# A change to a kernel

A Trainium2 kernel in raw Bass. Each change is traced through the code before it is run; then its result is given, and at the end why.

## The inputs

The reference program's inputs, by name, type and shape:

~~~text
r_dense_features: float32 [2048, 128]
ids: int32 [2048, 26]
tbl_0: float32 [12500, 128]
tbl_1: float32 [12500, 128]
tbl_2: float32 [1250, 128]
tbl_3: float32 [125000, 128]
tbl_4: float32 [1000, 128]
tbl_5: float32 [1000, 128]
tbl_6: float32 [1000, 128]
tbl_7: float32 [1250, 128]
tbl_8: float32 [1000, 128]
tbl_9: float32 [1000, 128]
tbl_10: float32 [1000, 128]
tbl_11: float32 [1000, 128]
tbl_12: float32 [1250, 128]
tbl_13: float32 [12500, 128]
tbl_14: float32 [1000, 128]
tbl_15: float32 [1250, 128]
tbl_16: float32 [1000, 128]
tbl_17: float32 [1250, 128]
tbl_18: float32 [1000, 128]
tbl_19: float32 [1000, 128]
tbl_20: float32 [12500, 128]
tbl_21: float32 [1000, 128]
tbl_22: float32 [12500, 128]
tbl_23: float32 [1250, 128]
tbl_24: float32 [12500, 128]
tbl_25: float32 [1250, 128]
W_top1: float32 [479, 512]
b_top1: float32 [512]
W_top2: float32 [512, 256]
b_top2: float32 [256]
W_top3: float32 [256, 1]
~~~

## The kernel

This version passes the check below. Lines that stand in the diff are not repeated here, as marked.

~~~python
from contextlib import ExitStack
import concourse.bass as bass
from concourse import mybir
F32 = mybir.dt.float32
F32R = mybir.dt.float32r
U32 = mybir.dt.uint32
I32 = mybir.dt.int32
ACT = mybir.ActivationFunctionType
ALU = mybir.AluOpType
P = 128
NT = 26
# ... lines 12 to 19 stand in the diff
TPP = 2
CW = TPP * P
STEPS = 8
H = STEPS // TPP
GQ = TPP * Q // STEPS
TG = 4
NK = (NF - 1) // 2
ROW = NF - 1
KT = 3
# ... lines 29 to 43 stand in the diff
    sizes = [n // parts + (j < n % parts) for j in range(parts)]
# ... lines 45 to 88 stand in the diff
            ("weigh", u), ("mlp3", u)]
def dlrm_tower(nc, dense, dense_cols, ids, ids_rows, ids_rows_extra, gathered, picked, w1_pairs, w1_dense, b1, w2, b2, w3, z_dram,
               out):
    B, D = dense.shape
    TILES = B // P
    NP = TILES // TPP
    N1 = w1_dense.shape[1]
    N2 = w2.shape[1]
    M1 = N1 // P
    M2 = N2 // P
    V = picked[0].shape[0]
    VC = 8
# ... lines 101 to 126 stand in the diff
        def psum(name, shape):
            return ctx.enter_context(nc.psum_tensor(name, shape, F32))
        def sem(name):
            return ctx.enter_context(nc.semaphore(name))
        ident = sb("ident", [P, P])
        idx = sb("idx", [P, TILES, NT], U32)
        x = sb("x", [P, XR, TG, D])
        with nc.sbuf_tensor("arrived", [P, OH + EXTRA, TD], F32) as arrived:
            pass
        table_lo = sb("table_lo", [P, OH, TD], F32R)
        w1_lo = sb("w1_lo", [P, KT + 1, N1], F32R)
        zt_lo = sb("zt_lo", [P, KT + 1, CW], F32R)
        table_hi = sb("table_hi", [P, OH, TD], F32R)
        w1_hi = sb("w1_hi", [P, KT + 1, N1], F32R)
# ... lines 141 to 147 stand in the diff
        w2_sb = sb("w2_sb", [P, M1, N2])
        w3_sb = sb("w3_sb", [P, M2])
        b1_sb = sb("b1_sb", [P, M1])
        b2_sb = sb("b2_sb", [P, M2])
        h12 = sb("h12", [P, M1 + M2, CW])
        h2w = sb("h2w", [P, CW])
        ones = sb("ones", [P, 1])
        y_sb = sb("y_sb", [1, 2, CW])
# ... lines 156 to 166 stand in the diff
            ks = slice(half * (KT + 1) // 2, (half + 1) * (KT + 1) // 2)
            high.append(w1_hi[0:VP, ks].rearrange("p k n -> p (k n)"))
            low.append(w1_lo[0:VP, ks].rearrange("p k n -> p (k n)"))
        high.append(zt_hi[0:VP].rearrange("p k n -> p (k n)"))
# ... lines 171 to 182 stand in the diff
        row_id_ready = sem("row_id_ready")
        raw_loaded = [sem(f"raw_loaded{i}") for i in range(OH + EXTRA)]
        high_ready = sem("high_ready")
        low_ready = sem("low_ready")
        w1_loaded = sem("w1_loaded")
# ... lines 188 to 194 stand in the diff
        dense_moved = sem("dense_moved")
# ... lines 196 to 216 stand in the diff
            def load_table(k):
                for first, end in LOADS:
                    sp.dma_start(raws[k][first:end], picked[k].rearrange("(p c) d -> p (c d)", c=VC)[first:end])\
                        .then_inc(raw_loaded[k], 16)
            def store_z(t):
                sp.wait_ge(dots_moved[0], (t + 1) * (H // 2))
                sp.wait_ge(dots_moved[1], (t + 1) * (H // 2))
                if t >= 2:
                    sp.wait_ge(zt_loaded[t % 2], (t // 2) * 16 * (KT + 1))
                for s in range(S):
                    sp.dma_start(zd[t % 2, 0:NF * ROW, s].rearrange("(f g) q -> f g q", f=NF),
                                 zs[NF * s:NF * s + NF, t % 2, s % PLANES, 0:ROW, :])\
                        .then_inc(z_stored[t % 2], 16)
# ... lines 230 to 240 stand in the diff
                    n = min(FPK, ROW - FPK * k)
                    first = FPK * k * NF + 1
                    rows = lines[first:first + n * NF].rearrange("(f g) b -> f g b", f=n)[:, 0:NK]
                    sp.dma_start(zt[u][0:n * NK, k, tl * P:(tl + 1) * P], rows).then_inc(zt_loaded[tl], 16)
                n = ROW - FPK * (KT - 1)
# ... lines 246 to 252 stand in the diff
            sp.dma_start(w2_sb[:], w2.rearrange("(k p) n -> p k n", p=P)).then_inc(weights_loaded, 16)
            with nc.allow_non_contiguous_dma(reason="a few hundred words, once"):
# ... lines 255 to 261 stand in the diff
                u, tl = divmod(t, TPP)
                store_z(t)
                if tl == 0 and u >= 2:
                    store_y(u - 2)
                load_z(t)
            store_z(TILES - 2)
            store_y(NP - 3)
            load_z(TILES - 2)
            store_z(TILES - 1)
            load_z(TILES - 1)
            store_y(NP - 2)
            store_y(NP - 1)
            for stored in y_stored:
                sp.wait_ge(stored, NP // 2 * 16)
        @block.gpsimd
        def _(pool):
            nc.gpsimd.iota(row_id[:], pattern=[[1, VC]], base=0, channel_multiplier=VC,
                           allow_small_or_imprecise_dtypes=True).then_inc(row_id_ready, 1)
            nc.gpsimd.memset(ident[:], 0.0).then_inc(ident_zeroed, 1)
            nc.gpsimd.memset(ones[:], 1.0).then_inc(ones_ready, 1)
            pool.wait_ge(ident_zeroed, 1)
            nc.gpsimd.affine_select(out=ident[:], in_=ident[:], compare_op=ALU.not_equal, fill=1.0, base=0,
                                    pattern=[[-1, P]], channel_multiplier=1).then_inc(ident_ready, 1)
# ... lines 285 to 291 stand in the diff
                    pool.indirect_dma_start(
                        x[:, n % XR, i, :], None, table,
                        bass.IndirectOffsetOnAxis(ap=idx[:, v * TPP + tl, f:f + 1], axis=0))\
# ... lines 295 to 328 stand in the diff
                    pe.wait_ge(dots_moved[k % 2], u * H + k // 2)
                for q in range(GQ):
                    four = xt[:, u % 2, (k * GQ + q) * S:(k * GQ + q + 1) * S, :].rearrange("p s f -> p (s f)")
                    mm = nc.tensor.matmul(ps_g[0:S * NF, k % 2, q, 0:S * NF], four, four, start=True, stop=True)
                mm.then_inc(dots_ready, 1)
            def mlp1(u):
                pe.wait_ge(zt_ready, u + 1)
                if u == 0:
# ... lines 337 to 345 stand in the diff
                        cols = zt_hl[u][z][0:rows, k, :]
                        if k < KT:
                            cols = cols.rearrange("p (t s q) -> p s t q", t=TPP, s=S)
# ... lines 349 to 372 stand in the diff
        @block.scalar
        def _(act):
            def load_dense(v):
                if v >= DN:
                    act.wait_ge(zt_ready, v - DN + 1)
                act.dma_start(dn[:, v % DN, :], dense_cols[v]).then_inc(dense_loaded[v % DN], 16)
            def load_ids_b(v, h):
                ks = slice(*OH_HALVES[h])
# ... lines 381 to 412 stand in the diff
                t = u * TPP + tl
                if g == 0 and t >= 2:
                    act.wait_ge(z_stored[t % 2], (t // 2) * 16 * S)
                for s, first, end in PIECES:
                    rows = slice(first, end)
                    last = nc.scalar.copy(zs[rows, t % 2, s % PLANES, :, g * GQ:(g + 1) * GQ],
                                          ps_g[rows, k % 2, :, s * NF:(s + 1) * NF].rearrange("p q g -> p g q"))
                last.then_inc(dots_moved[0], 1)
            def move_w1():
                act.wait_ge(w1_loaded, 32)
                nc.scalar.copy(w1_hi[0:KP, 0:KT, :], w1_raw[0:KP, 0:KT, :]).then_inc(w1_high_ready, 1)
                nc.scalar.copy(w1_hi[:, KT, :], w1_raw[:, KT, :]).then_inc(w1_high_ready, 1)
            def move_mlp1(u):
# ... lines 426 to 477 stand in the diff
            def move_dots(u, k):
                dve.wait_ge(dots_ready, u * STEPS + k + 1)
                tl, g = divmod(k, H)
                t = u * TPP + tl
                if g == 1 and t >= 2:
                    dve.wait_ge(z_stored[t % 2], (t // 2) * 16 * S)
                for s, first, end in PIECES:
                    rows = slice(first, end)
                    last = nc.vector.tensor_copy(zs[rows, t % 2, s % PLANES, :, g * GQ:(g + 1) * GQ],
                                                 ps_g[rows, k % 2, :, s * NF:(s + 1) * NF]
                                                 .rearrange("p q g -> p g q"))
                last.then_inc(dots_moved[1], 1)
            def split_w1():
                dve.wait_ge(w1_high_ready, 1)
                nc.vector.tensor_tensor(out=w1_lo[0:KP, 0:KT, :], in0=w1_raw[0:KP, 0:KT, :],
                                        in1=w1_hi[0:KP, 0:KT, :].bitcast(F32), op=ALU.subtract).then_inc(w1_ready, 1)
                dve.wait_ge(w1_high_ready, 2)
                nc.vector.tensor_tensor(out=w1_lo[:, KT, :], in0=w1_raw[:, KT, :],
                                        in1=w1_hi[:, KT, :].bitcast(F32), op=ALU.subtract).then_inc(w1_ready, 1)
# ... lines 497 to 503 stand in the diff
                    dve.wait_ge(loaded, (u + 1) * (16 * (KT + 1)))
                nc.vector.tensor_copy(hi[0:KP, 0:KT, :], zt[u][0:KP, 0:KT, :]).then_inc(zt_high_ready, 1)
                dve.wait_ge(zt_high_ready, 2 * u + 1)
                nc.vector.tensor_tensor(out=lo[:, KT, :], in0=dn[:, u % DN, :], in1=hi[:, KT, :].bitcast(F32),
                                        op=ALU.subtract)
                dve.wait_ge(zt_high_ready, 2 * u + 2)
                nc.vector.tensor_tensor(out=lo[0:KP, 0:KT, :], in0=zt[u][0:KP, 0:KT, :],
# ... lines 511 to 530 stand in the diff
                    serve[work[0]](*work[1:])
def kernel(**inputs):
    import numpy as _np
    import concourse.bacc as _bacc
    from concourse import mybir as _mybir
    from concourse.bass_utils import run_bass_kernel_spmd as _run
    nc = _bacc.Bacc("TRN2", target_bir_lowering=False, num_devices=1, dynamic_dma_scratch_size=8192)
    ids = _np.asarray(inputs["ids"])
    dense = _np.asarray(inputs["r_dense_features"])
    w1 = _np.asarray(inputs["W_top1"])
    B = ids.shape[0]
    tiles = B // P
    pairs = tiles // TPP
    rows = [inputs[f"tbl_{f}"].shape[0] for f in range(NT)]
    smallest = [f for f in range(NT) if rows[f] == min(rows)]
    picked = smallest[-OH:]
    extra = smallest[-OH - EXTRA:-OH]
    gathered = [f for f in range(NT) if f not in picked + extra] + extra[::-1]
    feature = [0] + [1 + t for t in gathered + picked]
    row = {}
    for i in range(NF):
        for j in range(i + 1, NF):
            row[i, j] = row[j, i] = len(row) // 2
    pair_of = [(f, f + k) if f + k < ROW else (f + 1, f + k - ROW) for f in range(NF - 1) for k in range(1, NK + 1)]
    pair_of += [(NF - 1, k) for k in range(NF - 1 - NK, NF - 1)]
    order = _np.array([row[feature[f], feature[g]] for f, g in pair_of])
    given = {f"tbl_{f}": _np.asarray(inputs[f"tbl_{f}"]) for f in range(NT)}
    given.update({name: _np.asarray(inputs[name]) for name in ["b_top1", "W_top2", "b_top2", "W_top3"]})
    given["dense"] = dense
    given["ids"] = ids
    given["w1_pairs"] = w1[order]
    given["w1_dense"] = w1[len(row) // 2:]
    given["dense_cols"] = dense.reshape(Q, S, pairs, TPP, -1).transpose(2, 4, 1, 3, 0).reshape(pairs, -1, CW)
    given["ids_rows"] = ids[:, picked].reshape(P, pairs, TPP, OH).transpose(1, 3, 2, 0).reshape(pairs, OH, CW)
    given["ids_rows_extra"] = ids[:, extra].reshape(P, pairs, TPP, EXTRA).transpose(1, 3, 2, 0)[:EARLY]\
        .reshape(EARLY, EXTRA, CW)
    arrays, a = {}, {}
    for name, value in given.items():
        value = _np.ascontiguousarray(value)
        arrays[f"in_{name}"] = value
        a[name] = nc.dram_tensor(f"in_{name}", value.shape, _mybir.dt.from_np(value.dtype), kind="ExternalInput").ap()
    z = nc.dram_tensor("z_scratch", (NF * (ROW + 1) + 1, S, TPP * Q), _mybir.dt.float32, kind="Internal").ap()
    out = nc.dram_tensor("out_y", (B,), _mybir.dt.float32, kind="ExternalOutput").ap()
    dlrm_tower(nc, a["dense"], a["dense_cols"], a["ids"], a["ids_rows"], a["ids_rows_extra"], [(t, a[f"tbl_{t}"]) for t in gathered],
               [a[f"tbl_{t}"] for t in picked + extra], a["w1_pairs"], a["w1_dense"], a["b_top1"], a["W_top2"],
               a["b_top2"], a["W_top3"], z, out)
    r = _run(nc, [arrays], core_ids=[0])
    y = r.results[0]["out_y"].reshape(pairs, S, TPP, Q)
    return _np.ascontiguousarray(y.transpose(3, 1, 0, 2)).reshape(B, 1)
~~~

## The check

Each version is built for the chip and then run in the instruction-level simulator with its race detector on. The run must end, and the outputs must be finite and agree with the reference within bounds. A version can fail by a data race, a semaphore race, a deadlock, NaN or inf, wrong values, a read of memory that it has not written, or a refusal by the build. The simulator fills memory that was never written with NaN and refuses most reads of bytes that still belong to an earlier tile. The race detector takes semaphore waits and drains, with what follows from them, as order. Queue order serves between TensorE's matmuls and transposes, except in the row-tile case below; on another engine it does not order a compute instruction's write after an earlier compute instruction's read, whatever the distance. It also counts as data races, when nothing orders them, two engines on one PSUM bank and 32-partition quadrant, reads included; two matmuls from different row tiles of one tiling mode into one bank and quadrant; and two Pool instructions in which different Q7 cores both read or both write the same 16 partitions, the cores being counted from each operand's start partition. A wait on an engine's compute instruction covers its earlier compute instructions. Most reads of SBUF or PSUM bytes last written under another tensor's name are refused, padding included.

## Change 1, to the kernel above

~~~diff
--- before.py
+++ after.py
@@ -12,8 +12,7 @@
 NF = NT + 1
 OH = 9
 EXTRA = 3
-EXTRA_OF = [3, 3]
-EARLY = len(EXTRA_OF)
+EARLY = 2
 NX = NF - OH
 S = 4
 Q = P // S
@@ -29,15 +28,16 @@
 FPK = NF // KT
 KP = FPK * NK
 XR = 5
+TB = 4
 DN = 3
 PLANES = 2
 PIECES = [(0, 0, NF), (1, 0, 2 * NF), (2, 32, 64), (2, 64, 3 * NF), (3, 64, 4 * NF)]
 LOADS = [(0, 112), (112, 125)]
 OH_HALVES = [(0, -(-OH // 2)), (-(-OH // 2), OH)]
+JOBS = [(k, min(k + 2, OH)) for k in range(0, OH, 2)]
+EARLY_IDS = [(0, 2), (2, 4), (4, 7), (7, OH)]
 def extras(v):
-    return EXTRA_OF[v] if v < EARLY else 0
-def picks_of(v):
-    return list(range(OH, OH + extras(v))) + list(range(OH)) if v else list(range(OH + extras(v)))
+    return EXTRA if v < EARLY else 0
 def groups_of(v):
     n = NX - 1 - extras(v)
     parts = -(-n // TG)
@@ -45,44 +45,53 @@
     return [(1 + sum(sizes[:j]), sizes[j]) for j in range(parts)]
 def shared(n, steps, k):
     return range(n * k // steps, n * (k + 1) // steps)
+def turns_of(v):
+    return [("turn", v, tl, j) for tl in range(TPP) for j in range(len(groups_of(v)))]
 def first_features():
-    works = [("table", 0), ("table", 1), ("dense", 0)]
-    turns = [("turn", 0, tl, j) for tl in range(TPP) for j in range(len(groups_of(0)))]
-    picks = picks_of(0)
-    done = 0
-    for k in picks:
-        works.append(("pick", 0, k))
+    turns = turns_of(0) + turns_of(1)
+    works = [("table", 0), ("begin",), ("table", 1), ("dense", 0), ("both", 0), ("table", 2), ("dense", 1)]
+    for k in range(1, OH + EXTRA):
+        works += [("both", k), turns[k - 1]]
         if k + 2 < OH + EXTRA:
             works.append(("table", k + 2))
-        n = max(0, (k - 1) * len(turns) // (len(picks) - 2))
-        works += turns[done:n]
-        done = max(done, n)
-    return works + turns[done:]
-def phase(u, pairs):
+    works.append(("w1",))
+    return works, turns[OH + EXTRA - 1:]
+def phase(u, pairs, late):
     v = u + 1
-    more = v < pairs
+    more = EARLY <= v < pairs
     works = [("dense", v)] if more else []
-    picks = picks_of(v) if more else []
-    turns = [("turn", v, tl, j) for tl in range(TPP) for j in range(len(groups_of(v)))] if more else []
+    picks = [("pick", v, j) for j in range(len(JOBS))] if more else []
+    turns = turns_of(v) if more else []
+    slots = [[turns[n] for n in shared(len(turns), STEPS, k)] for k in range(STEPS)]
+    if u == 0:
+        for n, k in enumerate((0, 3, 6)):
+            slots[k].append(late[n])
+        late = late[3:]
+    elif u == 1:
+        for n, turn in enumerate(late):
+            slots[n].insert(0, turn)
+    elif v == pairs:
+        slots[1] += late[:1]
+        slots[2] += late[1:]
+    if v == pairs - 1:
+        late = slots[STEPS - 1]
+        slots[STEPS - 1] = []
     if u >= 2:
         works.append(("weigh", u - 2))
     for k in range(STEPS):
-        works += [("pick", v, picks[n]) for n in shared(len(picks), STEPS, k)]
+        works += [picks[n] for n in shared(len(picks), STEPS, k)]
         if k == 1 and u >= 2:
             works.append(("mlp3", u - 2))
         if k == H and u:
             works.append(("split", u - 1))
         if k == H + 2 and u and more:
             works.append(("mlp2", u - 1))
-        now = [turns[n] for n in shared(len(turns), STEPS, k)]
-        works += now[:1] + [("dots", u, k)] + now[1:]
+        works += slots[k][:1] + [("dots", u, k)] + slots[k][1:]
         if k == H + 1 and u and more:
             works.append(("mlp1", u - 1))
         if k == STEPS - 2 and u + 2 < pairs:
             works.append(("load_dense", u + 2))
-        if k == STEPS - 2 and not u:
-            works.append(("w1",))
-    return works
+    return works, late
 def last_perceptrons(pairs):
     u = pairs - 1
     return [("mlp1", u - 1), ("mlp2", u - 1), ("split", u), ("weigh", u - 1), ("mlp1", u), ("mlp3", u - 1), ("mlp2", u),
@@ -101,26 +110,47 @@
     VP = V // VC
     HALF = VC // 2
     TD = VC * D
+    PW = 4 * CW
     assert D == P and V == VP * VC and VP <= P and NF * NK == NF * (NF - 1) // 2
-    program = first_features()
+    program, late = first_features()
     for u in range(NP):
-        program += phase(u, NP)
+        works, late = phase(u, NP, late)
+        program += works
     program += last_perceptrons(NP)
-    inflow = [work for work in program if work[0] in ("pick", "turn")]
-    place = {work: n for n, work in enumerate(inflow)}
-    picks = [work for work in inflow if work[0] == "pick"]
-    pick_place = {work: n for n, work in enumerate(picks)}
+    inflow = [work for work in program if work[0] in ("both", "pick", "turn")]
+    layers = {"mlp1": M1, "mlp2": M2, "mlp3": 1}
+    made = []
+    for work in program:
+        if work[0] in layers:
+            made += [work + (m,) for m in range(layers[work[0]])]
+        elif work in inflow:
+            made.append(work)
+    place = {work: n for n, work in enumerate(made)}
     last_of = {}
-    for n, work in enumerate(inflow):
-        for tl in range(TPP):
-            if work[0] == "pick" or work[2] == tl:
-                last_of[work[1], tl] = n
+    for work in inflow:
+        pairs = range(EARLY) if work[0] == "both" else work[1:2]
+        for v in pairs:
+            for tl in range(TPP):
+                if work[0] != "turn" or work[2] == tl:
+                    last_of[v, tl] = place[work]
+    banks, room_after, used_by = {}, {}, [-1] * TB
+    for n, work in enumerate(made):
+        first = sum(len(taken) for taken in banks.values())
+        banks[work] = [(first + i) % TB for i in range(len(range(*JOBS[work[2]])) if work[0] == "pick" else 1)]
+        room_after[work] = max(used_by[bank] for bank in banks[work]) + 1
+        for bank in banks[work]:
+            used_by[bank] = n
+    portions = []
+    for work in inflow:
+        if work[0] != "turn":
+            wide = work[0] == "both" or len(range(*JOBS[work[2]])) == 2
+            n = PW // (2 * CW if wide else CW)
+            portions += [(work, c, n) for c in range(0, VC, n)]
+    portion_place = {portion[:2]: n for n, portion in enumerate(portions)}
+    inner = [sum(p[1] + p[2] < VC for p in portions[:n + 1]) for n in range(len(portions))]
     groups = [(v, tl, j) for v in range(NP) for tl in range(TPP) for j in range(len(groups_of(v)))]
     group_place = {group: n for n, group in enumerate(groups)}
     landed = [sum(groups_of(g[0])[g[2]][1] for g in groups[n % XR:n + 1:XR]) for n in range(len(groups))]
-    layers = [work + (m,) for work in program if work[0] in ("mlp1", "mlp2", "mlp3")
-              for m in range({"mlp1": M1, "mlp2": M2, "mlp3": 1}[work[0]])]
-    layer_place = {layer: n for n, layer in enumerate(layers)}
     with ExitStack() as ctx:
         def sb(name, shape, dt=F32):
             return ctx.enter_context(nc.sbuf_tensor(name, shape, dt))
@@ -141,7 +171,7 @@
         zt_hi = sb("zt_hi", [P, KT + 1, CW], F32R)
         row_id = sb("row_id", [P, VC])
         ids_b = sb("ids_b", [P, OH, CW], I32)
-        onehot = sb("onehot", [P, VC, CW], F32R)
+        onehot = sb("onehot", [P, 2, PW], F32R)
         xt = sb("xt", [P, 2, CW, NF])
         dn = sb("dn", [P, DN, CW])
         zs = sb("zs", [P, 2, PLANES, NF, Q])
@@ -156,11 +186,12 @@
         h1 = h12[:, 0:M1]
         h2 = h12[:, M1:M1 + M2]
         w1_hl = [w1_hi, w1_lo]
-        zt_hl = [(zt_hi, zt_lo)] * (NP - 1)
-        zt_hl.append([part[:, 0].rearrange("p (k n) -> p k n", n=CW) for part in (table_hi, table_lo)])
+        zt_hl = [(zt_hi, zt_lo)] * (NP - 2)
+        for k in range(2):
+            zt_hl.append([part[:, k].rearrange("p (k n) -> p k n", n=CW) for part in (table_hi, table_lo)])
         w1_raw = arrived[:, OH:OH + 2].rearrange("p t (k n) -> p (t k) n", n=N1)
-        zt = [arrived[:, OH + 2 if u < NP - 1 else 0].rearrange("p (k n) -> p k n", n=CW) for u in range(NP)]
-        assert (KT + 1) * N1 == 2 * TD and (KT + 1) * CW == TD and EARLY * EXTRA <= M1 + M2 and EXTRA == 3
+        zt = [arrived[:, OH + 2 if u < NP - 2 else u - (NP - 2)].rearrange("p (k n) -> p k n", n=CW) for u in range(NP)]
+        assert (KT + 1) * N1 == 2 * TD and (KT + 1) * CW == TD and EARLY * EXTRA == M1 + M2 and EXTRA == 3
         high = [table_hi[0:VP, k] for k in range(OH)]
         low = [table_lo[0:VP, k] for k in range(OH)]
         for half in range(2):
@@ -171,12 +202,18 @@
         low.append(zt_lo[0:VP].rearrange("p k n -> p (k n)"))
         tables = [(high[k], low[k]) for k in range(OH + EXTRA)]
         raws = [arrived[0:VP, k] for k in range(OH + EXTRA)]
-        ids_extra = [h12[:, EXTRA * v:EXTRA * (v + 1)].rearrange("p k n -> p (k n)").bitcast(I32) for v in range(EARLY)]
+        ids_rooms = [ids_b[:].rearrange("p k n -> p (k n)")[:, 4 * CW * i:4 * CW * (i + 1)] for i in range(2)]
+        ids_rooms += [room[:, 0:n * EARLY * CW].bitcast(I32) for room, n in
+                      ((zs[:, 0:2].rearrange("p i r g q -> p (i r g q)"), 3),
+                       (zs[:, 0:2].rearrange("p i r g q -> p (i r g q)")[:, 3 * EARLY * CW:], OH - 7),
+                       (h12[:].rearrange("p k n -> p (k n)"), EXTRA))]
+        early_ids = [room.rearrange("p (v k n) -> p v k n", v=EARLY, n=CW) for room in ids_rooms]
+        early_part = {k: (i, k - first) for i, (first, end) in enumerate(EARLY_IDS + [(OH, OH + EXTRA)])
+                      for k in range(first, end)}
         ZR = NF * ROW + 1
         zd = z_dram.rearrange("r s q -> (r s q)")[0:2 * ZR * P].rearrange("(i r s q) -> i r s q", i=2, s=S, q=Q)
-        ps_t = psum("ps_t", [P, 2, TG * P])
+        ps = psum("ps", [P, TB, TG * P])
         ps_g = psum("ps_g", [P, 2, GQ, P])
-        ps_m = psum("ps_m", [P, 2, 2 * CW])
         ident_zeroed = sem("ident_zeroed")
         ident_ready = sem("ident_ready")
         ones_ready = sem("ones_ready")
@@ -188,7 +225,7 @@
         w1_high_ready = sem("w1_high_ready")
         w1_ready = sem("w1_ready")
         weights_loaded = sem("weights_loaded")
-        ids_extra_loaded = sem("ids_extra_loaded")
+        early_ids_loaded = [sem(f"early_ids_loaded{i}") for i in range(len(EARLY_IDS) + 1)]
         ids_b_loaded = [sem(f"ids_b_loaded{i}") for i in range(2)]
         idx_loaded = sem("idx_loaded")
         dense_loaded = [sem(f"dense_loaded{i}") for i in range(DN)]
@@ -196,21 +233,19 @@
         x_loaded = [sem(f"x_loaded{i}") for i in range(XR)]
         onehot_made = sem("onehot_made")
         onehot_used = sem("onehot_used")
-        tp_ready = sem("tp_ready")
-        tp_moved = sem("tp_moved")
+        ps_ready = sem("ps_ready")
+        ps_moved = sem("ps_moved")
         dots_ready = sem("dots_ready")
         dots_moved = [sem(f"dots_moved{i}") for i in range(2)]
         z_stored = [sem(f"z_stored{i}") for i in range(2)]
         zt_loaded = [sem(f"zt_loaded{i}") for i in range(TPP)]
         zt_high_ready = sem("zt_high_ready")
         zt_ready = sem("zt_ready")
-        mlp_ready = sem("mlp_ready")
-        mlp_moved = sem("mlp_moved")
         h2w_begun = sem("h2w_begun")
         h2w_ready = sem("h2w_ready")
         y_stored = [sem(f"y_stored{i}") for i in range(2)]
         def bank_of_layer(u, layer, m):
-            return ps_m[:, layer_place[layer, u, m] % 2, 0:CW]
+            return ps[:, banks[layer, u, m][0], 0:CW]
         block = ctx.enter_context(nc.Block())
         @block.sync
         def _(sp):
@@ -230,11 +265,11 @@
             def load_z(t):
                 u, tl = divmod(t, TPP)
                 if u == 0 and tl == 0:
-                    sp.wait_ge(tp_ready, place["pick", EARLY - 1, OH + 2] + 1)
-                elif tl == 0 and u == NP - 1:
-                    sp.wait_ge(tp_ready, len(inflow))
-                elif tl == 0:
-                    sp.wait_ge(mlp_ready, layer_place["mlp1", u - 1, M1 - 1] + 1)
+                    sp.wait_ge(ps_ready, place["both", OH + 2] + 1)
+                elif tl == 0 and u == NP - 2:
+                    sp.wait_ge(ps_ready, place["pick", NP - 1, 0] + 1)
+                elif tl == 0 and u < NP - 2:
+                    sp.wait_ge(ps_ready, place["mlp1", u - 1, M1 - 1] + 1)
                 sp.wait_ge(z_stored[t % 2], (t // 2 + 1) * 16 * S)
                 lines = zd[t % 2].rearrange("r s q -> r (s q)")
                 for k in range(KT):
@@ -246,7 +281,7 @@
                 rows = lines[ROW * ROW + ROW - NK:ROW * ROW + ROW]
                 sp.dma_start(zt[u][n * NK:(n + 1) * NK, KT - 1, tl * P:(tl + 1) * P], rows).then_inc(zt_loaded[tl], 16)
             def store_y(u):
-                sp.wait_ge(mlp_moved, layer_place["mlp3", u, 0] + 1)
+                sp.wait_ge(ps_moved, place["mlp3", u, 0] + 1)
                 sp.dma_start(out[u * CW:(u + 1) * CW].rearrange("(o b) -> o b", o=1), y_sb[:, u % 2]).then_inc(y_stored[u % 2], 16)
             for k in range(OH + EXTRA):
                 load_table(k)
@@ -255,7 +290,7 @@
                 sp.dma_start(w3_sb[:], w3.rearrange("(k p) o -> p (k o)", p=P)).then_inc(weights_loaded, 16)
                 sp.dma_start(b1_sb[:], b1.rearrange("(k p) -> p k", p=P)).then_inc(weights_loaded, 16)
                 sp.dma_start(b2_sb[:], b2.rearrange("(k p) -> p k", p=P)).then_inc(weights_loaded, 16)
-            sp.wait_ge(tp_ready, max(place["pick", EARLY - 1, OH], place["pick", EARLY - 1, OH + 1]) + 1)
+            sp.wait_ge(ps_ready, place["both", OH + 1] + 1)
             sp.dma_start(w1_raw[0:KP, 0:KT], w1_pairs.rearrange("(k p) n -> p k n", k=KT)).then_inc(w1_loaded, 16)
             sp.dma_start(w1_raw[:, KT], w1_dense).then_inc(w1_loaded, 16)
             for t in range(TILES - TPP):
@@ -285,7 +320,7 @@
             pool.wait_ge(idx_loaded, 16)
             for n, (v, tl, j) in enumerate(groups):
                 if n >= XR:
-                    pool.wait_ge(tp_ready, place[("turn",) + groups[n - XR]] + 1)
+                    pool.wait_ge(ps_ready, place[("turn",) + groups[n - XR]] + 1)
                 first, count = groups_of(v)[j]
                 for i in range(count):
                     f, table = gathered[first - 1 + i]
@@ -295,34 +330,44 @@
                         .then_inc(x_loaded[n % XR], 16)
         @block.tensor
         def _(pe):
-            def pick(v, k):
-                n = place["pick", v, k]
-                pn = pick_place["pick", v, k]
-                if n >= 2:
-                    pe.wait_ge(tp_moved, n - 1)
-                if v == 0:
-                    pe.wait_ge(low_ready, k + 1)
-                for c in range(VC):
-                    if c % HALF == 0:
-                        pe.wait_ge(onehot_made, 2 * pn + c // HALF + 1)
-                    for part in (1, 0):
-                        mm = nc.tensor.matmul(ps_t[:, n % 2, 0:CW], tables[k][part][:, c * D:(c + 1) * D], onehot[0:VP, c, :],
-                                              start=(c == 0 and part == 1), stop=(c == VC - 1 and part == 0))
-                    if c == HALF - 1:
-                        mm.then_inc(onehot_used, 1)
-                mm.then_inc(tp_ready, 1)
+            def wait_for_room(*work):
+                if room_after[work] > 0:
+                    pe.wait_ge(ps_moved, room_after[work])
+            def portion_of(work, c, n):
+                at = portion_place[work, c]
+                ks = range(*JOBS[work[2]]) if work[0] == "pick" else [work[1]]
+                width = EARLY * CW if work[0] == "both" else CW
+                pe.wait_ge(onehot_made, at + 1)
+                for i in range(n):
+                    for m, k in enumerate(ks):
+                        first = (i * len(ks) + m) * width
+                        for part in (1, 0):
+                            mm = nc.tensor.matmul(ps[:, banks[work][m], 0:width],
+                                                  tables[k][part][:, (c + i) * D:(c + i + 1) * D],
+                                                  onehot[0:VP, at % 2, first:first + width],
+                                                  start=(c + i == 0 and part == 1),
+                                                  stop=(c + i == VC - 1 and part == 0))
+                mm.then_inc(*((onehot_used, 1) if c + n < VC else (ps_ready, 1)))
+            def both(k):
+                wait_for_room("both", k)
+                pe.wait_ge(low_ready, k + 1)
+                for c in range(0, VC, 2):
+                    portion_of(("both", k), c, 2)
+            def pick(v, j):
+                wait_for_room("pick", v, j)
+                size = PW // (CW * len(range(*JOBS[j])))
+                for c in range(0, VC, size):
+                    portion_of(("pick", v, j), c, size)
             def turn(v, tl, j):
-                n = place["turn", v, tl, j]
                 g = group_place[v, tl, j]
-                if n >= 2:
-                    pe.wait_ge(tp_moved, n - 1)
+                wait_for_room("turn", v, tl, j)
                 pe.wait_ge(x_loaded[g % XR], 16 * landed[g])
                 for i in range(groups_of(v)[j][1]):
-                    mm = nc.tensor.transpose(ps_t[:, n % 2, i * P:(i + 1) * P], x[:, g % XR, i, :], ident[:])
-                mm.then_inc(tp_ready, 1)
+                    mm = nc.tensor.transpose(ps[:, banks["turn", v, tl, j][0], i * P:(i + 1) * P], x[:, g % XR, i, :], ident[:])
+                mm.then_inc(ps_ready, 1)
             def dots(u, k):
                 if k % H == 0:
-                    pe.wait_ge(tp_moved, last_of[u, k // H] + 1)
+                    pe.wait_ge(ps_moved, last_of[u, k // H] + 1)
                 if k == 0:
                     pe.wait_ge(dense_moved, u + 1)
                 if u or k >= 2:
@@ -337,9 +382,7 @@
                     pe.wait_ge(w1_ready, 2)
                     pe.wait_ge(weights_loaded, 16 * 4)
                 for m in range(M1):
-                    n = layer_place["mlp1", u, m]
-                    if n >= 2:
-                        pe.wait_ge(mlp_moved, n - 1)
+                    wait_for_room("mlp1", u, m)
                     products = [(k, w, z) for k in range(KT + 1) for w, z in ((1, 0), (0, 1), (0, 0))]
                     for k, w, z in products:
                         rows = KP if k < KT else D
@@ -349,24 +392,24 @@
                         mm = nc.tensor.matmul(bank_of_layer(u, "mlp1", m), w1_hl[w][0:rows, k, m * P:(m + 1) * P],
                                               cols, start=((k, w, z) == products[0]),
                                               stop=((k, w, z) == products[-1]))
-                    mm.then_inc(mlp_ready, 1)
+                    mm.then_inc(ps_ready, 1)
             def mlp2(u):
                 for m in range(M2):
-                    pe.wait_ge(mlp_moved, layer_place["mlp2", u, m] - 1)
+                    wait_for_room("mlp2", u, m)
                     for k in range(M1):
-                        if m == 0 and k == M1 - 1:
-                            pe.wait_ge(mlp_moved, layer_place["mlp1", u, M1 - 1] + 1)
+                        if m == 0:
+                            pe.wait_ge(ps_moved, place["mlp1", u, k] + 1)
                         mm = nc.tensor.matmul(bank_of_layer(u, "mlp2", m), w2_sb[:, k, m * P:(m + 1) * P], h1[:, k, :],
                                               start=(k == 0), stop=(k == M1 - 1))
-                    mm.then_inc(mlp_ready, 1)
+                    mm.then_inc(ps_ready, 1)
             def mlp3(u):
                 pe.wait_ge(h2w_ready, u + 1)
-                pe.wait_ge(mlp_moved, layer_place["mlp3", u, 0] - 1)
+                wait_for_room("mlp3", u, 0)
                 mm = nc.tensor.matmul(bank_of_layer(u, "mlp3", 0)[0:1], ones[:], h2w[:], start=True, stop=True)
-                mm.then_inc(mlp_ready, 1)
+                mm.then_inc(ps_ready, 1)
             pe.wait_ge(ident_ready, 1)
             pe.wait_ge(ones_ready, 1)
-            serve = {"pick": pick, "turn": turn, "dots": dots, "mlp1": mlp1, "mlp2": mlp2, "mlp3": mlp3}
+            serve = {"both": both, "pick": pick, "turn": turn, "dots": dots, "mlp1": mlp1, "mlp2": mlp2, "mlp3": mlp3}
             for work in program:
                 if work[0] in serve:
                     serve[work[0]](*work[1:])
@@ -381,32 +424,50 @@
                 act.dma_start(ids_b[:, ks, :].rearrange("p k n -> p (k n)"),
                               ids_rows[v:v + 1, ks].rearrange("o k n -> o (k n)")
                               .to_broadcast([P, (ks.stop - ks.start) * CW])).then_inc(ids_b_loaded[h], 16)
-            def load_ids_extra(v):
-                act.dma_start(ids_extra[v], ids_rows_extra[v:v + 1].rearrange("o k n -> o (k n)")
-                              .to_broadcast([P, EXTRA * CW])).then_inc(ids_extra_loaded, 16)
+            def load_early_ids(i):
+                rows = ids_rows[0:EARLY, slice(*EARLY_IDS[i])] if i < len(EARLY_IDS) else ids_rows_extra
+                for v in range(EARLY):
+                    act.dma_start(early_ids[i][:, v].rearrange("p k n -> p (k n)"),
+                                  rows[v:v + 1].rearrange("o k n -> o (k n)").to_broadcast([P, rows.shape[1] * CW]))\
+                        .then_inc(early_ids_loaded[i], 16)
             def round_table(k):
                 act.wait_ge(raw_loaded[k], 16 * len(LOADS))
                 nc.scalar.copy(high[k], raws[k]).then_inc(high_ready, 1)
+            def round_next_table(k):
+                if k + 1 < OH + EXTRA:
+                    round_table(k + 1)
+                if k + 3 <= len(EARLY_IDS):
+                    load_early_ids(k + 3)
             def move_dense(v):
                 if v >= 2:
                     act.wait_ge(dots_ready, (v - 1) * STEPS)
                 act.wait_ge(dense_loaded[v % DN], 16 * (v // DN + 1))
                 nc.scalar.copy(xt[:, v % 2].rearrange("p (tq s) f -> p s tq f", s=S)[:, :, :, 0],
                                dn[:, v % DN, :].rearrange("p (s tq) -> p s tq", s=S)).then_inc(dense_moved, 1)
-            def move_pick(v, k):
-                n = place["pick", v, k]
-                act.wait_ge(tp_ready, n + 1)
+            def move_both(k):
+                n = place["both", k]
+                act.wait_ge(ps_ready, n + 1)
                 feature = NX + k if k < OH else NX - 1 - (k - OH)
-                nc.scalar.copy(xt[:, v % 2, :, feature], ps_t[:, n % 2, 0:CW]).then_inc(tp_moved, 1)
-                for h, (_, end) in enumerate(OH_HALVES):
-                    if k == end - 1 and v + 1 < NP:
+                nc.scalar.copy(xt[:].rearrange("p i b f -> p (i b) f")[:, :, feature], ps[:, banks["both", k][0], :]).then_inc(ps_moved, 1)
+                if k == EARLY_IDS[1][1] - 1:
+                    for h in range(len(OH_HALVES)):
+                        load_ids_b(EARLY, h)
+            def move_pick(v, j):
+                n = place["pick", v, j]
+                first, end = JOBS[j]
+                act.wait_ge(ps_ready, n + 1)
+                for m, k in enumerate(range(first, end)):
+                    last = nc.scalar.copy(xt[:, v % 2, :, NX + k], ps[:, banks["pick", v, j][m], 0:CW])
+                last.then_inc(ps_moved, 1)
+                for h, (_, stop) in enumerate(OH_HALVES):
+                    if first < stop <= end and v + 1 < NP:
                         load_ids_b(v + 1, h)
             def move_turn(v, tl, j):
                 n = place["turn", v, tl, j]
                 first, count = groups_of(v)[j]
-                act.wait_ge(tp_ready, n + 1)
+                act.wait_ge(ps_ready, n + 1)
                 nc.scalar.copy(xt[:, v % 2, tl * P:(tl + 1) * P, first:first + count],
-                               ps_t[:, n % 2, 0:count * P].rearrange("p (f b) -> p b f", f=count)).then_inc(tp_moved, 1)
+                               ps[:, banks["turn", v, tl, j][0], 0:count * P].rearrange("p (f b) -> p b f", f=count)).then_inc(ps_moved, 1)
             def move_dots(u, k):
                 act.wait_ge(dots_ready, u * STEPS + k + 1)
                 tl, g = divmod(k, H)
@@ -426,52 +487,66 @@
                 if u == 0:
                     act.wait_ge(weights_loaded, 16 * 4)
                 for m in range(M1):
-                    act.wait_ge(mlp_ready, layer_place["mlp1", u, m] + 1)
+                    act.wait_ge(ps_ready, place["mlp1", u, m] + 1)
                     nc.scalar.activation(h1[:, m, :], bank_of_layer(u, "mlp1", m), ACT.Relu,
-                                         bias=b1_sb[:, m:m + 1]).then_inc(mlp_moved, 1)
+                                         bias=b1_sb[:, m:m + 1]).then_inc(ps_moved, 1)
             def move_mlp2(u):
                 for m in range(M2):
-                    act.wait_ge(mlp_ready, layer_place["mlp2", u, m] + 1)
+                    act.wait_ge(ps_ready, place["mlp2", u, m] + 1)
                     nc.scalar.activation(h2[:, m, :], bank_of_layer(u, "mlp2", m), ACT.Relu,
-                                         bias=b2_sb[:, m:m + 1]).then_inc(mlp_moved, 1)
+                                         bias=b2_sb[:, m:m + 1]).then_inc(ps_moved, 1)
             def move_mlp3(u):
-                act.wait_ge(mlp_ready, layer_place["mlp3", u, 0] + 1)
+                act.wait_ge(ps_ready, place["mlp3", u, 0] + 1)
                 if u >= 2:
                     act.wait_ge(y_stored[u % 2], (u // 2) * 16)
-                nc.scalar.copy(y_sb[:, u % 2, :], bank_of_layer(u, "mlp3", 0)[0:1]).then_inc(mlp_moved, 1)
+                nc.scalar.copy(y_sb[:, u % 2, :], bank_of_layer(u, "mlp3", 0)[0:1]).then_inc(ps_moved, 1)
             act.dma_start(idx[:].rearrange("p t f -> p (t f)"),
                           ids.bitcast(U32).rearrange("(p t) f -> p (t f)", p=P)).then_inc(idx_loaded, 16)
-            load_ids_b(0, 0)
+            load_early_ids(0)
             load_dense(0)
-            load_ids_b(0, 1)
-            for v in range(EARLY):
-                load_ids_extra(v)
+            load_early_ids(1)
+            round_table(0)
+            load_early_ids(2)
             load_dense(1)
-            serve = {"table": round_table, "dense": move_dense, "pick": move_pick, "turn": move_turn, "dots": move_dots,
+            serve = {"table": round_next_table, "both": move_both, "dense": move_dense, "pick": move_pick, "turn": move_turn, "dots": move_dots,
                      "load_dense": load_dense, "w1": move_w1, "mlp1": move_mlp1, "mlp2": move_mlp2, "mlp3": move_mlp3}
             for work in program:
                 if work[0] in serve and not (work[0] == "dots" and work[2] % 2):
                     serve[work[0]](*work[1:])
         @block.vector
         def _(dve):
-            def make_onehot(v, k):
-                pn = pick_place["pick", v, k]
-                if k < OH:
-                    dve.wait_ge(ids_b_loaded[0 if k < OH_HALVES[0][1] else 1], (v + 1) * 16)
-                    ids_k = ids_b[0:VP, k, :]
+            def make_onehots(at):
+                work, c, n = portions[at]
+                if work[0] == "both":
+                    i, k = early_part[work[1]]
+                    dve.wait_ge(early_ids_loaded[i], 16 * EARLY)
+                    ids_k = early_ids[i][0:VP, :, k, :]
+                    width = EARLY * CW
                 else:
-                    dve.wait_ge(ids_extra_loaded, 16 * EARLY)
-                    ids_k = ids_extra[v][0:VP, (k - OH) * CW:(k - OH + 1) * CW]
-                for c in range(VC):
-                    if c == 0 and pn:
-                        dve.wait_ge(onehot_used, pn)
-                    elif c == HALF and pn:
-                        w = picks[pn - 1]
-                        dve.wait_ge(tp_ready, place[w] + 1)
-                    last = nc.vector.tensor_scalar(onehot[0:VP, c, :], ids_k,
-                                                   row_id[0:VP, c:c + 1], None, ALU.is_equal)
-                    if c % HALF == HALF - 1:
-                        last.then_inc(onehot_made, 1)
+                    first, end = JOBS[work[2]]
+                    for h, half in enumerate(OH_HALVES):
+                        if first < half[1] and end > half[0]:
+                            dve.wait_ge(ids_b_loaded[h], (work[1] - EARLY + 1) * 16)
+                    ids_k = ids_b[0:VP, first:end, :]
+                    width = (end - first) * CW
+                if at >= 2:
+                    old, old_c, old_n = portions[at - 2]
+                    if old_c + old_n < VC:
+                        dve.wait_ge(onehot_used, inner[at - 2])
+                    else:
+                        dve.wait_ge(ps_ready, place[old] + 1)
+                for i in range(n):
+                    last = nc.vector.tensor_scalar(onehot[0:VP, at % 2, i * width:(i + 1) * width]
+                                                   .rearrange("p (k n) -> p k n", n=CW), ids_k,
+                                                   row_id[0:VP, c + i:c + i + 1], None, ALU.is_equal)
+                last.then_inc(onehot_made, 1)
+            def make_rest(*work):
+                at = portion_place[work, 0] + 2
+                while at < len(portions) and portions[at][0] == work:
+                    make_onehots(at)
+                    at += 1
+                for first in range(at, min(at + 2, len(portions))):
+                    make_onehots(first)
             def split_table(k):
                 dve.wait_ge(high_ready, k + 1)
                 nc.vector.tensor_tensor(out=low[k], in0=raws[k], in1=high[k].bitcast(F32), op=ALU.subtract).then_inc(low_ready, 1)
@@ -497,7 +572,7 @@
             def split_zt(u):
                 hi, lo = zt_hl[u]
                 if u:
-                    dve.wait_ge(mlp_ready, layer_place["mlp1", u - 1, M1 - 1] + 1)
+                    dve.wait_ge(ps_ready, place["mlp1", u - 1, M1 - 1] + 1)
                 dve.wait_ge(dense_loaded[u % DN], 16 * (u // DN + 1))
                 nc.vector.tensor_copy(hi[:, KT, :], dn[:, u % DN, :]).then_inc(zt_high_ready, 1)
                 for loaded in zt_loaded:
@@ -511,20 +586,22 @@
                                         in1=hi[0:KP, 0:KT, :].bitcast(F32), op=ALU.subtract).then_inc(zt_ready, 1)
             def weigh_h2(u):
                 if u:
-                    dve.wait_ge(mlp_ready, layer_place["mlp3", u - 1, 0] + 1)
-                dve.wait_ge(mlp_moved, layer_place["mlp2", u, 0] + 1)
+                    dve.wait_ge(ps_ready, place["mlp3", u - 1, 0] + 1)
+                dve.wait_ge(ps_moved, place["mlp2", u, 0] + 1)
                 nc.vector.tensor_scalar(h2w[:], h2[:, 0, :], w3_sb[:, 0:1], None, ALU.mult).then_inc(h2w_begun, 1)
                 dve.wait_ge(h2w_begun, u + 1)
-                dve.wait_ge(mlp_moved, layer_place["mlp2", u, M2 - 1] + 1)
+                dve.wait_ge(ps_moved, place["mlp2", u, M2 - 1] + 1)
                 nc.vector.scalar_tensor_tensor(out=h2w[:], in0=h2[:, 1, :], scalar=w3_sb[:, 1:2], in1=h2w[:],
                                                op0=ALU.mult, op1=ALU.add).then_inc(h2w_ready, 1)
-            def next_onehot(v, k):
-                pn = pick_place["pick", v, k] + 1
-                if pn < len(picks):
-                    make_onehot(*picks[pn][1:])
-            dve.wait_ge(row_id_ready, 1)
-            make_onehot(0, 0)
-            serve = {"table": split_table, "pick": next_onehot, "dots": move_dots, "w1": split_w1, "split": split_zt,
+            def begin():
+                dve.wait_ge(row_id_ready, 1)
+                make_onehots(0)
+                make_onehots(1)
+            def both(k):
+                make_rest("both", k)
+            def pick(v, j):
+                make_rest("pick", v, j)
+            serve = {"table": split_table, "begin": begin, "both": both, "pick": pick, "dots": move_dots, "w1": split_w1, "split": split_zt,
                      "weigh": weigh_h2}
             for work in program:
                 if work[0] in serve and not (work[0] == "dots" and work[2] % 2 == 0):
~~~

### Trace

1. Hunks in order.
   - EXTRA_OF becomes `EARLY = 2`. TB, JOBS and EARLY_IDS are added.
   - The schedule is rebuilt: "both" works, paired picks, late turns, and an earlier "w1".
   - `made`, `banks`, `room_after`, `portions` and `inner` are computed.
   - `onehot` becomes [P, 2, 1024].
   - `zt` and `zt_hl` get two final places, in table slots 0 and 1.
   - Early ids go into ids_b, zs and h12.
   - ps_t and ps_m merge into `ps`; the tp_* and mlp_* semaphores merge into ps_ready and ps_moved.
   - SP, Pool, PE, ACT and DVE waits are rewritten to match.

2. Sizes. The asserts give TD = 1024, N1 = 512 and M1+M2 = 6; VC = 8, NX = 18. `ps` is 4 banks of 512 fp32. `ps_g` is 2*8*128 words, also 4 banks, so the total is the 8 banks that exist. Onehot had 8*256 words and now has 2*1024, so SBUF does not grow. A "both" matmul has 512 columns, exactly one bank.

3. Schedule, first part. Early groups: n = 14, 4 parts, 8 turns per pair, 16 in all. `turns[k - 1]` for k = 1..11 uses 0..10, and five stay late: (1,0,3) and (1,1,0..3). Phase 0 puts three at k = 0, 3, 6. Phase 1 inserts (1,1,2) in slot 0 and (1,1,3) in slot 1. dots(1,0) needs (1,0,3) and dots(1,4) needs (1,1,3); both are earlier. Tables: 0, 1, 2, then `("table", k + 2)` for k = 1..9 gives 3..11, each before its "both".

4. Does the order (1,1,2), (2,0,0), (1,1,3) break the gather ring? Groups are numbered 14, 16, 15 in that order. Slots are 4, 1, 0. Pool issues 15 after turn 10 and 16 after turn 11, both long past. Group 20 waits for `place` of 15 and group 21 for that of 16. Each slot has one group in flight, so `16 * landed[g]` is exact and the inversion is harmless.

5. Late turns at the end. With 10 turns, slot 7 holds numbers 8 and 9, (NP-1,1,3) and (NP-1,1,4). They move to slots 1 and 2 of the last phase, before dots(NP-1,4). `last_of` is taken from the final order, so that wait is right.

6. Counters. PE raises ps_ready once per `made` item: both and pick only on the portion with c+n = VC, otherwise onehot_used. ACT raises ps_moved once per item, the pick only on `last`. Both walk `program`, and layers expand by m in the same order. Every increment of each comes from one engine, in order, so a count names one item.

7. Banks. both(0..) takes bank 0, then both 1 takes bank 1, turn 0 bank 2, both 2 bank 3, turn 1 bank 0. For the last, room_after = 0+1, so PE waits until both(0) has been copied. A pair pick takes two banks and waits on the later of their users. The only reader of `ps` is ACT, and its copy precedes its increment. Reuse is closed by `pe.wait_ge(ps_moved, room_after[work])`.

8. One-hot ring. both: 4 portions of 2 chunks. Pair pick: 4 of 2. Last pick: 2 of 4. `begin` makes portions 0 and 1; both(0) makes 2, 3, then 4, 5. Portion 4 waits for inner[2] = 3 and portion 5 for ps_ready of both(0). For a two-portion pick, at = start+2 already belongs to the next work, and the final loop makes its two. Nothing is skipped or doubled. PE reads at `(i * len(ks) + m) * width`, DVE writes (k n) at i*width with the wider width; these agree.

9. Can DVE block for ever? both(k) on DVE needs PE to finish both(k), which needs low_ready k+1 and older ACT moves. split_table(k) stands earlier in DVE's program, and ACT has rounded table k even earlier through `round_next_table`. pick(2,0) needs ids_b_loaded[0] at 16, issued by ACT at both(3). Later loads come from job (4,6) for half 0 and (8,9) for half 1. Job (4,6) waits for both halves. No cycle appears.

10. Early id rooms. Parts 0 and 1 fill ids_b words 0..2047 (k = 0..3). zs has 2*2*27*32 = 3456 words; parts 2 and 3 take 1536 and 1024. h12 takes exactly 6*256. Each has its own semaphore at 32, the full count of both DMAs. ids_b is overwritten at `EARLY_IDS[1][1] - 1` = 3 after ps_ready of both(3), so the one-hots of k = 0..3 have been read. zs is first written by move_dots(0,0); dots(0,0) waits for ps_moved past both(11), so the DVE reads are over. h12 is first written by mlp1(0), later still. Parts 3 and 4 are loaded at ACT's table 0 and 1, before need.

11. Aliasing. `arrived` is freed before table_lo, w1_lo and zt_lo are made, 9+2+1 slots, so low[k] lies over raws[k]. Does any DMA hit live low parts? w1_raw (slots 9, 10) waits for both(10); PE has read low 9 and 10. zt slot 11 waits for both(11). zt[NP-2] lies on table_lo[0] and zt[NP-1] on table_lo[1], both last used by pick(NP-1, 0). `sp.wait_ge(ps_ready, place["pick", NP - 1, 0] + 1)` precedes both, since SP reaches NP-1 later. Data is read as zt under `arrived`, then lo is written under table_lo before PE reads it.

12. The high side: split(NP-2) writes table_hi[0] after mlp1(NP-3), which is at k = 5 of phase NP-2; pick(NP-1,0) is at k = 1. Ordered. split(0) has no wait of its own, but the second lookahead portion of both(11) on DVE waited for ps_ready of both(11), so zt_hi and zt_lo are free.

13. Could load_z(NP-2) mix with the increments of NP-3 in zt_loaded, now that the mlp1 wait is gone? store_z(t) first waits for `(t // 2) * 16 * (KT + 1)` on the same tl. Older loads have landed, so no mixing.

14. Moved "w1": ACT waits for w1_loaded, SP for both(10); ACT has passed move_both(11), so w1_hi is unread. DVE follows w1_high_ready. SP's other work ahead of it is only loads. No hang.

15. Perceptrons. mlp2 m = 0 waits for each h1 part. m = 1 follows on PE. h2 rewriting by mlp2(u) stands after ACT's mlp3(u-1), which needs h2w_ready. h1 rewriting waits for PE's mlp1(u), after mlp2(u-1). SP's mlp1(u-1) wait at load_z(2u) needs k = 5 of phase u; split(u-1) needs only loads already issued and, for u >= 2, the earlier mlp1(u-2).

16. Values. Extras k = 9..11 go to features 17, 16, 15, matching `extra[::-1]`; turns cover 1..14. Copying 512 columns to xt as (i b) puts v = 0 and 1 in their slots. Operands are int32 SBUF to fp32r out on DVE, with an fp32 [P, 1] scalar; legal.

17. Forecast: a pass. The riskiest new access is the zt load over table_lo[0], closed by the wait on pick(NP-1, 0). Remaining doubt is in the builder's handling of the new rearranged views.

Verdict before the run: it passes the check (chance of passing: 84 in 100).

### Result

The version passed the check. It also gave the right result on a Trainium2 chip.

## Why change 1 passed

A near version failed with a data race:

~~~text
RaceCondition: Single-core race (core 0)
READ(h12) without proper synchronization with prior op WRITE(h12) which is Activation instruction #399, but this READ is only synchronized with Activation instructions through #398.
Prior Instruction I-4618 : ACT Activation wait:S[ps_ready]>=162 out=[dt.float32@h12_set+256:[[1536, 128], [1, 256]]] in=[dt.float32@ps_set+512:[[2048, 128], [1, 256]], dt.float32@b1_sb_set+1:[[4, 128], [1, 1]], 1, 0] func=ActivationFunctionType.Relu  update:S[ps_moved]++1
[cut]
~~~

From that version to this one:

~~~diff
--- before.py
+++ after.py
@@ -398,6 +398,6 @@
                     wait_for_room("mlp2", u, m)
                     for k in range(M1):
-                        if m == 0 and k == M1 - 1:
-                            pe.wait_ge(ps_moved, place["mlp1", u, M1 - 1] + 1)
+                        if m == 0:
+                            pe.wait_ge(ps_moved, place["mlp1", u, k] + 1)
                         mm = nc.tensor.matmul(bank_of_layer(u, "mlp2", m), w2_sb[:, k, m * P:(m + 1) * P], h1[:, k, :],
                                               start=(k == 0), stop=(k == M1 - 1))
~~~

The easiest place to break was `mlp2`'s read of `h1`. Before the change, two banks and the wait `layer_place["mlp2", u, m] - 1` meant that room for `mlp2` m = 0 already implied that `h1` parts 0 to 2 were moved; only k = M1 - 1 needed its own wait. With `TB = 4` in one rotation, `wait_for_room` guarantees less. In `last_perceptrons`, `mlp1` and `mlp2` of u - 1 are adjacent: the four `mlp1` items take banks 0 to 3, `mlp2` m = 0 returns to bank 0, and its `room_after` covers `mlp1` m = 0 alone.

The near version kept only the k = M1 - 1 wait. Its message fits: the unprotected write is `h12_set+256`, part 1, with bias `b1_sb_set+1` from `ps_set+512`, bank 1, and the read is covered only through Activation #398, likely part 0. The reader is not named; it is likely the k = 1 matmul. `ps_ready>=162` means place 161, which fits NP = 8: 28 + 6 * 22 = 160 items precede this `mlp1`.

Here `pe.wait_ge(ps_moved, place["mlp1", u, k] + 1)` orders each part before its read. The rule, that a read on another engine needs a wait covering its write, stands in the message and in the Trainium skill's picture of unsynchronized engines.

The trace in hindsight. The forecast was right. Step 15 decided it: "mlp2 m = 0 waits for each h1 part", with m = 1 behind it on PE. It did not count what the room wait alone would cover, which is where the near version fell. Step 17 ranked the zt load over table_lo[0] as riskiest; the near run shows that the `h1` read also hung on a single line. Step 17's doubt, the rearranged views, is settled by the pass for this build; NP = 8 follows from the input shapes and fits the near message.

To carry over. When buffers that two streams rotate through are merged or increased in number, recount which data reads had relied on the old room wait, above all where producer and consumer stand adjacent in the schedule, and check that each has its own wait.
